# A change to a kernel

A Trainium2 kernel in raw Bass. Each change is traced through the code before it is run; then its result is given, and at the end why.

## The inputs

The reference program's inputs, by name, type and shape:

~~~text
x: float32 [12500, 256]
src: int32 [200000]
dst: int32 [200000]
L0_gnn_eps: float32 [1]
L0_gnn_W1: float32 [256, 512]
L0_gnn_b1: float32 [512]
L0_gnn_W2: float32 [512, 256]
L0_gnn_b2: float32 [256]
L0_gnn_gamma: float32 [256]
L0_gnn_beta: float32 [256]
L0_ffn_gate_w: float32 [256, 8]
L0_ffn_gate_b: float32 [8]
L0_ffn_w1: float32 [8, 256, 1024]
L0_ffn_b1: float32 [8, 1024]
L0_ffn_w2: float32 [8, 1024, 256]
L0_ffn_b2: float32 [8, 256]
~~~

## The kernel

This version passes the check below. Parts that the changes do not touch are left out, as marked.

~~~python
import math
from contextlib import ExitStack
from dataclasses import dataclass
import numpy as np
import concourse.bass as bass
from concourse import mybir
ALU = mybir.AluOpType
ACT = mybir.ActivationFunctionType
AX = mybir.AxisListType
RMAX = bass.bass_isa.ReduceOp.max
F32 = mybir.dt.float32
F16 = mybir.dt.float16
I32 = mybir.dt.int32
P = 128
N = 12500
D = 256
NE = 200000
NX = 8
F = 1024
CAP = -(-5 * N // (4 * NX))
DK = D // P
H1 = 2 * D
H1C = H1 // P
FC = F // P
QT = 4
QN = QT * P
# ... lines 27 to 38 left out
HT = FIRST[NU]
# ... lines 40 to 47 left out
HG = _group
SINGLE = 40 * RG
NG = -(-(ET - HT) // GT)
NIT = -(-NG // RG)
EP = HT + NG * GT
PT = 4
NP = EP // PT
# ... lines 55 to 60 left out
SLOTS = QN * -(-CAP // QN)
SG = SLOTS // QN
ROW = D + 12
R5 = 5
X_SCALE, W_SCALE, MID_SCALE = 2.0 ** 10, 2.0 ** 8, 2.0 ** 4
# ... lines 66 to 71 left out
TILES, MIXED = {}, {}
# ... lines 73 to 98 left out
def walk(engine, stages, count, ring):
    def step(s):
        for stage, lag in stages:
            if 0 <= s - lag < count:
                stage(s - lag, (s - lag) % ring, (s - lag) // ring)
    for s in range(ring):
        step(s)
    with engine.Fori(1, count // ring - 1) as it:
        for j in range(ring):
            for stage, lag in stages:
                stage(it * ring + j - lag, (j - lag) % ring, it if j >= lag else it - 1)
    for s in range(count - ring, count + max(lag for _, lag in stages)):
        step(s)
def wait_count(engine, sem, value, register, step=1):
    if isinstance(value, int):
        engine.wait_ge(sem, value)
    else:
        engine.wait_ge(sem, register)
        engine.reg_add(register, register, step)
def counter(engine, name, start):
    register = engine.alloc_register(name)
    engine.reg_mov(register, start)
    return register
def at(q, n=1):
    return bass.ds(q * n, n)
def kernel_program(nc, x, src, dst, src_tail, dst_tail, eps, W1, b1, W2, b2, gamma, beta, gate_w, gate_b,
                   w1, xb1, w2, xb2, out):
    table = nc.dram_tensor("table", (P, NB, 2 * D), F16, kind="Internal").ap()
# ... lines 127 to 129 left out
    with ExitStack() as whole:
# ... lines 131 to 139 left out
        with ExitStack() as gnn:
# ... lines 141 to 146 left out
            with ExitStack() as edges:
                def lend(name, shape, dt):
                    return edges.enter_context(nc.sbuf_tensor(name, shape, dt))
                words, cols = halves.lend(I32, NG), halves.lend(I32, HG)
# ... lines 151 to 161 left out
                b1s = lend("b1s", [P, H1C], F32)
                b2s = lend("b2s", [P, DK], F32)
                with ExitStack() as signals:
                    norm = stage_norm(nc, signals, x, src, dst, src_tail, dst_tail, eps, b1, b2, gamma, beta, table,
# ... lines 166 to 223 left out
def stage_norm(nc, signals, x, src, dst, src_tail, dst_tail, eps, b1, b2, gamma, beta, table, rows_of, targets,
               ident, epsc, nodes, plan, halves, w1f, w2f, W1s, W2s, b1s, b2s, gam, bet):
    with ExitStack() as ctx:
        def sb(name, shape, dt):
            return ctx.enter_context(nc.sbuf_tensor(name, shape, dt))
        def sem(name):
            return signals.enter_context(nc.semaphore(name))
# ... lines 231 to 243 left out
        ends = sb("n_ends", [P, 2 * NP + 2 * HT], F32)
# ... lines 245 to 256 left out
        high = block[:, 0, 0:HT]
# ... lines 258 to 267 left out
        s_pad, s_src, s_dst, s_w, s_eps = sem("n_pad"), sem("n_src"), sem("n_dst"), sem("n_w"), sem("n_eps_in")
# ... lines 269 to 275 left out
        def norm_sync(sp):
            def load(q, j, rnd):
# ... lines 278 to 288 left out
            sp.dma_start(epsb[:, :], eps.unsqueeze(0).broadcast_to((P, 1))).then_inc(s_eps, 16)
# ... lines 290 to 314 left out
        def norm_gpsimd(pool):
# ... lines 316 to 332 left out
            nc.gpsimd.affine_select(out=ident[:, :], in_=ident[:, :], compare_op=ALU.not_equal, fill=1.0,
                                    base=0, pattern=[[-1, P]], channel_multiplier=1).then_inc(s_id, 1)
            pool.wait_ge(s_ends, 1)
            nc.gpsimd.partition_all_reduce(most[:, :], ends[:, :], P, RMAX).then_inc(s_most, 1)
            pool.wait_ge(s_self, 1)
            pool.wait_ge(s_id, 2)
        def norm_scalar(act):
            with nc.allow_non_contiguous_dma(reason="small vectors"):
                for tile, vector in ((b1s, b1), (b2s, b2), (gam, gamma), (bet, beta)):
                    act.dma_start(tile[:, :], vector.rearrange("(c p) -> p c", p=P)).then_inc(s_w, 16)
            def std(q, j, rnd):
                act.wait_ge(s_var, q + 1)
                nc.scalar.activation(sd[:, j, :], mv[:, j, :, 1], ACT.Sqrt, scale=1.0 / X_SCALE**2,
                                     bias=epsl[:, 0:1]).then_inc(s_std, 1)
            def parts(q, j, rnd):
                act.wait_ge(s_rst, q * 2 + 2)
                for t in range(QT):
                    ins = nc.scalar.activation(nodes[:, at(q), t * D:(t + 1) * D].rearrange("p a d -> p (a d)"),
                                               xin[:, j, t, :], ACT.Identity,
                                               bias=off[:, j, t:t + 1], scale=rsl[:, j, t:t + 1])
# ... lines 353 to 356 left out
                nc.scalar.activation(pair[:, j, :, 0:D], quad_rows(q), ACT.Identity).then_inc(s_hi, 1)
# ... lines 358 to 360 left out
            act.wait_ge(s_w, 64)
        def norm_vector(dve):
# ... lines 363 to 367 left out
            def then(ins):
                link[0] += 1
                ins.then_inc(s_rng, 1)
                dve.wait_ge(s_rng, link[0])
# ... lines 372 to 386 left out
            def norm(q, j, rnd):
                dve.wait_ge(s_std, q + 1)
                nc.vector.reciprocal(rsl[:, j, :], sd[:, j, :]).then_inc(s_rst, 1)
# ... lines 390 to 392 left out
            def low(q, j, rnd):
# ... lines 394 to 398 left out
            def extremes():
# ... lines 400 to 409 left out
                dve.sem_inc(s_ends, 1)
            def sources():
# ... lines 412 to 419 left out
                dve.sem_inc(s_rows, 1)
# ... lines 421 to 493 left out
            def columns():
# ... lines 495 to 514 left out
            dve.sem_inc(s_plan, 1)
        return Norm(norm_sync, norm_gpsimd, norm_scalar, norm_vector, s_tab, s_kept, s_lo, s_self, s_plan, s_id)
def stage_edges(nc, norm, halves, table, rows_of, targets, buf, ident, nodes, plan, stats, w1f, w2f, W1, W2, W1s, W2s, b1s,
                b2s):
    with ExitStack() as ctx:
        def sb(name, shape, dt):
            return ctx.enter_context(nc.sbuf_tensor(name, shape, dt))
        def psum(name, shape, dt):
            return ctx.enter_context(nc.psum_tensor(name, shape, dt))
        def sem(name):
            return ctx.enter_context(nc.semaphore(name))
        OR = 6
        BANKS = 4
# ... lines 528 to 545 left out
        some = sb("e_some", [P, 2, PT], I32)
# ... lines 547 to 549 left out
        product = tally[:, BANKS - 1, :]
        up = psum("e_up", [P, 2, QN], F32)
        s_w = sem("e_w")
# ... lines 553 to 557 left out
        s_hrow, s_turn, s_hT, s_up, s_mid, s_down, s_h2 = (
# ... lines 559 to 579 left out
        def tiles_at(n, r):
            tiles = TILES.get(n, ())
# ... lines 582 to 594 left out
        with nc.Block() as block:
            @block.sync
            def _(sp):
# ... lines 598 to 603 left out
                sp.wait_ge(norm.s_plan, 1)
                with sp.If(general_rounds(sp) > 0):
                    with sp.Fori(0, general_rounds(sp)) as g:
                        sp.wait_ge(s_pfree, g + 1)
                        sp.dma_start(some[:, 0, :], rows_of[:, at(g, PT)]).then_inc(s_pin, 16)
                        sp.dma_start(some[:, 1, :], targets[:, at(g, PT)]).then_inc(s_pin, 16)
# ... lines 610 to 630 left out
            def _(pool):
                norm.gpsimd(pool)
                pool.wait_ge(norm.s_kept, 32)
# ... lines 634 to 643 left out
                pool.wait_ge(norm.s_plan, 1)
                with pool.If(general_rounds(pool) > 0):
                    with pool.Fori(0, general_rounds(pool)):
                        pool.wait_ge(s_pin, pinned)
                        pool.reg_add(pinned, pinned, 32)
                        for t in range(PT):
                            pool.indirect_dma_start(
                                some_rows[:, t, :], None, table.rearrange("p h d -> (p h) d"),
                                bass.IndirectOffsetOnAxis(ap=some[:, 0, t:t + 1], axis=0)).then_inc(s_pgot, 16)
# ... lines 653 to 675 left out
            def _(pe):
                turn = counter(pe, "turn", 1)
                pe.sem_inc(s_pfree, 1)
                pe.wait_ge(s_init, 1)
                pe.wait_ge(norm.s_plan, 1)
                pe.wait_ge(norm.s_id, 2)
                with pe.If(general_rounds(pe) > 0):
                    with pe.Fori(0, general_rounds(pe)) as g:
                        first, end_ = block_range(pe, pe.value_load(ranges_of[0:1, at(g)], min_val=0, max_val=1 << 14))
                        pe.wait_ge(s_pgot, g * (16 * PT) + 16 * PT)
                        with pe.Fori(first, end_):
                            pe.wait_ge(s_phot, turn)
                            pe.wait_ge(s_padd, turn)
# ... lines 689 to 695 left out
                        pe.wait_ge(s_psum, pe.snap(pe.snap(turn) - 1))
                        pe.sem_inc(s_pfree, 1)
                    pe.reg_mov(turn, 1)
                pe.sem_inc(s_tile, OR)
                pe.sem_inc(s_used, 2)
# ... lines 701 to 712 left out
                def gathered(n, r):
# ... lines 714 to 717 left out
                    with pe.Fori(0, left):
                        place = pe.snap(turn) % 2
                        pe.wait_ge(s_hot, turn)
                        pe.wait_ge(s_add, turn)
# ... lines 722 to 728 left out
                    pe.wait_ge(s_sum, turn)
                    pe.sem_inc(s_free, 1)
# ... lines 731 to 745 left out
                def quad(q, width=QN):
# ... lines 747 to 768 left out
                    ins.then_inc(s_down, 1)
                pe.reg_mov(turn, SINGLE + 1)
                pe.wait_ge(s_w, 32)
# ... lines 772 to 785 left out
            def _(act):
                norm.scalar(act)
                act.wait_ge(norm.s_lo, NQ)
                act.wait_ge(norm.s_self, 1)
                for q in range(OWN):
                    nc.scalar.activation(nodes[:, q, :], nodes[:, q, :], ACT.Identity,
                                         scale=plan.selfs[:, 0:1]).then_inc(s_own, 1)
                def blank(u):
# ... lines 794 to 798 left out
                    for i in range(COUNT_ZEROS):
                        a, b = i * ZR * ROW, min((i + 1) * ZR * ROW, HI * CW // 2)
                        nc.scalar.activation(all_counts[:, a:b], zero[:, 0:b - a], ACT.Identity).then_inc(s_blank, 1)
                def quad(q, width=QN):
                    k = ORDER.index(q)
                    act.wait_ge(s_turn, k + 1)
                    nc.scalar.activation(hT[:, :, 0:width], up[:, :, 0:width], ACT.Identity).then_inc(s_hT, 1)
                    for c in range(H1C):
                        act.wait_ge(s_up, k * H1C + (c + 1))
                        nc.scalar.activation(mid[:, c, 0:width], up[:, c % 2, 0:width], ACT.Relu,
                                             bias=b1s[:, c:c + 1]).then_inc(s_mid, 1)
                    act.wait_ge(s_down, k + 1)
                    for c in range(DK):
                        nc.scalar.activation(nodes[:, q, c * QN:c * QN + width], up[:, c, 0:width], ACT.Identity,
                                             bias=b2s[:, c:c + 1]).then_inc(s_h2, 1)
                act.wait_ge(norm.s_plan, 1)
                act.dma_start(W1s[:, :, :], W1.rearrange("(k p) f -> p k f", p=P)).then_inc(s_w, 16)
                act.dma_start(W2s[:, :, :], W2.rearrange("(k p) f -> p k f", p=P)).then_inc(s_w, 16)
# ... lines 817 to 825 left out
            def _(dve):
                norm.vector(dve)
                turn = counter(dve, "turn", 1)
# ... lines 829 to 834 left out
                dve.wait_ge(norm.s_kept, 32)
                dve.wait_ge(s_own, OWN)
                dve.wait_ge(s_own2, NQ - OWN)
                def one_hot(rows, number, place, tiles, s_made):
                    nc.vector.tensor_scalar(rel[:, place, 0:tiles], rows, plan.base[:, block_no(number)], None,
                                            ALU.subtract).then_inc(s_made, 1)
                    dve.wait_ge(s_made, turn)
# ... lines 842 to 845 left out
                def add_sums(place, number):
                    row = blocks_of[:, block_no(number), :].rearrange("p a d -> p (a d)")
                    return nc.vector.scalar_tensor_tensor(out=row, in0=sums[:, place, 0:D], scalar=1.0 / X_SCALE,
                                                          in1=row, op0=ALU.mult, op1=ALU.add)
                dve.sem_inc(s_padd, 1)
                with dve.If(general_rounds(dve) > 0):
                    with dve.Fori(0, general_rounds(dve)) as g:
                        first, end_ = block_range(dve, dve.value_load(ranges_of[0:1, at(g)], min_val=0, max_val=1 << 14))
                        dve.wait_ge(s_pin, g * 32 + 32)
                        nc.vector.tensor_copy(somef[:, :], some[:, 1, :]).then_inc(s_flush, 1)
                        dve.wait_ge(s_flush, g + 1)
                        with dve.Fori(first, end_) as number:
                            one_hot(somef[:, :], dve.snap(number), 0, PT, s_prel).then_inc(s_phot, 1)
                            dve.wait_ge(s_psum, turn)
                            dve.wait_ge(s_padd, turn)
                            add_sums(0, dve.snap(number)).then_inc(s_padd, 1)
                            dve.reg_add(turn, turn, 1)
                    dve.wait_ge(s_padd, turn)
# ... lines 864 to 866 left out
                dve.sem_inc(s_sum, 1)
                dve.sem_inc(s_add, 1)
# ... lines 869 to 871 left out
                def add_window(place, group):
                    for b, mask in ((0, plan.above), (1, plan.below)):
                        row = blocks_of[:, block_no(dve.snap(dve.snap(last) + b)), :].rearrange("p a d -> p (a d)")
# ... lines 875 to 893 left out
                def gathered(n, r):
# ... lines 895 to 898 left out
                    with dve.Fori(0, windows) as window:
# ... lines 900 to 903 left out
                        dve.wait_ge(s_rel, turn)
# ... lines 905 to 908 left out
                        dve.wait_ge(s_sum, turn)
                        dve.wait_ge(s_add, turn)
# ... lines 911 to 914 left out
                def then(ins):
                    flushed[0] += 1
                    ins.then_inc(s_spread, 1)
                    dve.wait_ge(s_spread, flushed[0])
                def one_hots(t):
# ... lines 920 to 922 left out
                    nc.vector.tensor_scalar(tall[:, t % OR, KEY:OH], plan.iota[:, 0:P], plan.low[:, t:t + 1], None,
                                            ALU.is_equal).then_inc(s_tall, 1)
# ... lines 925 to 948 left out
                def spread(u, turns):
# ... lines 950 to 952 left out
                    for half in range(2):
                        for b, mask in ((0, plan.upper), (1, plan.lower)):
                            row = blocks_of[:, block_no(dve.snap(first + b)), :].rearrange("p a d -> p (a d)")
# ... lines 956 to 984 left out
                dve.wait_ge(s_sum, turn)
                dve.wait_ge(s_add, turn)
# ... lines 987 to 1006 left out
def stage_route(nc, signals, x, gate_w, gate_b, buf, out, ident, epsc, nodes, stats, gam, bet, w1, xb1, w2, w1f, w2f,
                b1f, halves):
    with ExitStack() as ctx:
        def sb(name, shape, dt):
            return ctx.enter_context(nc.sbuf_tensor(name, shape, dt))
        def psum(name, shape, dt):
            return ctx.enter_context(nc.psum_tensor(name, shape, dt))
        def sem(name):
            return signals.enter_context(nc.semaphore(name))
# ... lines 1016 to 1018 left out
        scale = sb("r_scale", [P, DK], F32)
# ... lines 1020 to 1030 left out
        row = sb("r_row", [P, R5, QT, ROW], F32)
# ... lines 1032 to 1050 left out
        tiles = sb("r_tiles", [1, 2, NX], I32)
# ... lines 1052 to 1061 left out
        s_w, s_whi, s_split, s_tiles = sem("r_w"), sem("x_whi"), sem("x_split"), sem("x_tiles_s")
# ... lines 1063 to 1071 left out
        def route_sync(sp):
            sp.dma_start(gw[:, :, :], gate_w.rearrange("(k p) e -> p k e", p=P)).then_inc(s_gw, 16)
            sp.dma_start(gb[:, :], gate_b.unsqueeze(0).broadcast_to((P, NX))).then_inc(s_gw, 16)
            load_expert(sp, nc, w1, xb1, w2, w1f, w2f, b1f, 0, s_w)
            def load(q, j, rnd):
# ... lines 1077 to 1084 left out
            def store(q, j, rnd):
                sp.wait_ge(s_x2, q + 1)
                if isinstance(q, int) and q == NQ - 1:
                    sp.dma_start(out[q * QN:q * QN + P, :], row[:, j, 0, 0:D]).then_inc(s_out[j], 16)
                    sp.dma_start(out[q * QN + P:N, :], row[0:N - q * QN - P, j, 1, 0:D]).then_inc(s_out[j], 16)
                else:
                    sp.dma_start(out[at(q, QN), :].rearrange("(t p) d -> p t d", p=P),
                                 row[:, j, :, 0:D]).then_inc(s_out[j], 16)
# ... lines 1093 to 1097 left out
        def route_gpsimd(pool):
            nc.gpsimd.memset(row[:, :, :, D + 3:D + 4], 0.0).then_inc(s_rows, 1)
# ... lines 1100 to 1106 left out
            nc.gpsimd.affine_select(out=tri[:, :], in_=ones[:, :], compare_op=ALU.is_ge, fill=0.0,
                                    base=0, pattern=[[1, P]], channel_multiplier=-1).then_inc(s_tri, 1)
            bound = pool.to_reg(NX * SLOTS - 1)
            def scatter(q, j):
# ... lines 1111 to 1118 left out
        def route_tensor(pe):
            def turn(q, j, rnd):
# ... lines 1121 to 1147 left out
            def counts(q, j, rnd):
# ... lines 1149 to 1154 left out
                for t in range(QT - 1):
                    ins = nc.tensor.matmul(count[:, t + 1:QT, :], ones[:, :],
                                           hot[:, t, :].unsqueeze(1).broadcast_to((P, QT - 1 - t, NX)),
# ... lines 1158 to 1161 left out
            walk(pe, [(turn, 1), (counts, 4), (gate, 3), (turn_back, 2)], NQ, R5)
            pe.wait_ge(s_slot, NQ)
            nc.tensor.matmul(count[:, 0, :], ones[:, :], seen[:, NQ % R5, :], start=True, stop=True).then_inc(s_count, 1)
        def route_scalar(act):
            act.wait_ge(s_bn, 1)
            nc.scalar.activation(bns[:, :], bnv[:, :, 1], ACT.Sqrt, bias=epsc[:, 0:1]).then_inc(s_bnsd, 1)
            act.wait_ge(s_gw, 32)
            nc.scalar.activation(gwh[:, :, :], gw[:, :, :], ACT.Identity, scale=W_SCALE).then_inc(s_gwh, 1)
            act.wait_ge(s_bn, 2)
            def norm(q, j, rnd):
                if not (isinstance(q, int) and q == 0):
                    act.wait_ge(s_turn, q)
                for k in range(DK):
                    ins = nc.scalar.activation(
                        hbn[:, k, :], nodes[:, at(q), k * QN:(k + 1) * QN].rearrange("p a b -> p (a b)"),
                        ACT.Identity, bias=shift[:, k:k + 1], scale=scale[:, k:k + 1])
                ins.then_inc(s_hbn, 1)
            def rows(q, j, rnd):
# ... lines 1180 to 1182 left out
                for t in range(QT):
                    ins = nc.scalar.activation(xn[:, t, :], row[:, j, t, 0:D], ACT.Identity,
                                               bias=row[:, j, t, D + 1:D + 2], scale=row[:, j, t, D:D + 1])
                ins.then_inc(s_xn, 1)
            def std(q, j, rnd):
                act.wait_ge(s_var, q + 1)
                nc.scalar.activation(sd[:, j, :], mv[:, j, :, 1], ACT.Sqrt, bias=epsc[:, 0:1]).then_inc(s_std, 1)
            def columns(q, j, rnd):
# ... lines 1191 to 1193 left out
                nc.scalar.activation(xTh[:, :, :], back[:, :, :], ACT.Identity, scale=X_SCALE).then_inc(s_xT, 1)
            walk(act, [(columns, 3), (rows, 2), (norm, 0), (std, 1)], NQ, R5)
            act.wait_ge(s_w, 48)
            nc.scalar.activation(halves.w1h[:, 0, :, :], w1f[:, :, :], ACT.Identity, scale=W_SCALE)
            nc.scalar.activation(halves.w2h[:, 0, :, :], w2f[:, :, :], ACT.Identity, scale=W_SCALE).then_inc(s_whi, 1)
        def route_vector(dve):
# ... lines 1200 to 1203 left out
            nc.vector.reciprocal(bnr[:, :], bns[:, :]).then_inc(s_node, 1)
            dve.wait_ge(s_node, 1)
            nc.vector.tensor_tensor(scale[:, :], bnr[:, :], gam[:, :], ALU.mult).then_inc(s_node, 1)
            dve.wait_ge(s_node, 2)
            nc.vector.tensor_tensor(ms[:, :], bnv[:, :, 0], scale[:, :], ALU.mult).then_inc(s_node, 1)
# ... lines 1209 to 1211 left out
            nc.vector.scalar_tensor_tensor(out=gwl[:, :, :], in0=gw[:, :, :], scalar=W_SCALE, in1=gwh[:, :, :],
# ... lines 1213 to 1215 left out
            nc.vector.tensor_scalar(pad[:, :], node1[:, :], float(N), SKIP, ALU.is_gt,
# ... lines 1217 to 1222 left out
            stat_seen = counter(dve, "r_stat_seen", R5)
            def add(q, j, rnd):
# ... lines 1225 to 1232 left out
                nc.vector.tensor_tensor(row[:, j, :, 0:D], turned[:, :, :], xin[:, j, :, :],
                                        ALU.add).then_inc(s_x2, 1)
                dve.wait_ge(s_x2, q + 1)
                for t in range(QT):
                    ins = nc.vector.bn_stats(st[:, j, t, :], row[:, j, t, 0:D])
# ... lines 1238 to 1242 left out
            def low_columns(q, j, rnd):
# ... lines 1244 to 1247 left out
            def norm(q, j, rnd):
                dve.wait_ge(s_std, q + 1)
                nc.vector.reciprocal(row[:, j, :, D], sd[:, j, :]).then_inc(s_rstd, 1)
                dve.wait_ge(s_rstd, q * 2 + 1)
                nc.vector.scalar_tensor_tensor(out=row[:, j, :, D + 1], in0=mv[:, j, :, 0], scalar=-1.0,
                                               in1=row[:, j, :, D], op0=ALU.mult, op1=ALU.mult
# ... lines 1254 to 1265 left out
            def route(q, j, rnd):
# ... lines 1267 to 1269 left out
                picked(q, 1, nc.vector.scalar_tensor_tensor(
                    out=lg[:, :, :], in0=logit[:, :, :], scalar=1.0 / (X_SCALE * W_SCALE),
                    in1=gb[:, :].unsqueeze(1).broadcast_to((P, QT, NX)), op0=ALU.mult, op1=ALU.add))
# ... lines 1273 to 1282 left out
                picked(q, 3, nc.vector.tensor_tensor(row[:, j, :, D + 4:ROW], lg[:, :, :],
                                                     mx[:, :].unsqueeze(2).broadcast_to((P, QT, NX)), ALU.subtract))
# ... lines 1285 to 1289 left out
                picked(q, 4, nc.vector.scalar_tensor_tensor(
                    out=cand[:, :, :], in0=row[:, j, :, D + 4:ROW], scalar=0.0,
                    in1=rev[:, :].unsqueeze(1).broadcast_to((P, QT, NX)), op0=ALU.is_ge, op1=ALU.mult))
                if before:
                    placed(p, 4, nc.vector.tensor_scalar(over[:, :], pos[:, :], float(CAP), SKIP, ALU.is_gt, ALU.mult))
# ... lines 1295 to 1301 left out
                picked(q, 6, nc.vector.tensor_tensor(hot[:, :, :], rev[:, :].unsqueeze(1).broadcast_to((P, QT, NX)),
                                                     best[:, :].unsqueeze(2).broadcast_to((P, QT, NX)),
                                                     ALU.is_equal))
                if before:
                    placed(p, 6, nc.vector.tensor_scalar(row[:, i, :, D + 2], node1[:, at(p, QT)], 1.0, None, ALU.mult))
# ... lines 1307 to 1314 left out
            def last_slots(p, i):
# ... lines 1316 to 1323 left out
                placed(p, 4, nc.vector.tensor_scalar(over[:, :], pos[:, :], float(CAP), SKIP, ALU.is_gt, ALU.mult))
                placed(p, 4)
                placed(p, 5, nc.vector.tensor_tensor(slot2[:, :], slot[:, :], over[:, :], ALU.add))
                placed(p, 6, nc.vector.tensor_scalar(row[:, i, :, D + 2], node1[:, at(p, QT)], 1.0, None, ALU.mult))
# ... lines 1328 to 1330 left out
            walk(dve, [(low_columns, 3), (add, 1), (route, 3), (norm, 1)], NQ, R5)
            last_slots(NQ - 1, (NQ - 1) % R5)
            dve.wait_ge(s_count, NQ + 1)
            nc.vector.tensor_scalar(tiles[:, 0, :], count[0:1, 0, :], float(CAP), float(P - 1), ALU.min,
                                    ALU.add).then_inc(s_tiles, 1)
            dve.wait_ge(s_tiles, 1)
            nc.vector.tensor_scalar(tiles[:, 1, :], tiles[:, 0, :], 7, None, ALU.arith_shift_right).then_inc(s_tiles, 1)
            dve.wait_ge(s_tiles, 2)
            nc.vector.scalar_tensor_tensor(out=halves.words[:, :], in0=tiles[:, 1, 1:NX:2], scalar=32.0,
                                           in1=tiles[:, 1, 0:NX:2], op0=ALU.mult, op1=ALU.add).then_inc(s_tiles, 1)
            dve.wait_ge(s_whi, 1)
            nc.vector.tensor_scalar(halves.b1[:, 0, :], b1f[:, :], MID_SCALE, None, ALU.mult)
            nc.vector.scalar_tensor_tensor(out=halves.w1l[:, 0, :, :], in0=w1f[:, :, :], scalar=W_SCALE,
                                           in1=halves.w1h[:, 0, :, :], op0=ALU.mult, op1=ALU.subtract)
            nc.vector.scalar_tensor_tensor(out=halves.w2l[:, 0, :, :], in0=w2f[:, :, :], scalar=W_SCALE,
# ... lines 1346 to 1348 left out
def stage_experts(nc, route, buf, w1, xb1, w2, xb2, out, ident, w1f, w2f, b1f, halves):
    with ExitStack() as ctx:
        def sb(name, shape, dt):
            return ctx.enter_context(nc.sbuf_tensor(name, shape, dt))
        def psum(name, shape, dt):
            return ctx.enter_context(nc.psum_tensor(name, shape, dt))
        def sem(name):
            return ctx.enter_context(nc.semaphore(name))
        NS = NX * SG
        R8 = 2 * SG
# ... lines 1359 to 1364 stand in the diff
        xn = sb("x_xn", [P, QT, D], F32)
        xTh = sb("x_xTh", [P, 2, DK, QN], F16)
        xTl = sb("x_xTl", [P, 2, DK, QN], F16)
        midf = sb("x_midf", [P, MB, QN], F32)
        midh = sb("x_midh", [P, 2, FC, QN], F16)
        midl = sb("x_midl", [P, 2, FC, QN], F16)
        ex = sb("x_ex", [P, QT, NX], F32)
        tot = sb("x_tot", [P, QT], F32)
# ... lines 1373 to 1386 stand in the diff
        s_row = [sem(f"x_row{j}") for j in range(RW)]
        s_scat = [sem(f"x_scat{j}") for j in range(RW)]
        s_w, s_whi, s_split, s_tiles = sem("x_w"), route.s_whi, route.s_split, route.s_tiles
        s_xn, s_turn, s_xT, s_xlo, s_up, s_mid, s_mlo, s_down, s_exp, s_meta, s_yv, s_res = (
            sem("x_xn_s"), sem("x_turn"), sem("x_xT_s"), sem("x_xlo"), sem("x_up_s"), sem("x_mid_s"), sem("x_mlo"),
            sem("x_down_s"), sem("x_exp"), sem("x_meta"), sem("x_yv"), sem("x_res_s"))
        def expert(j, rnd):
            return rnd * 2 + j // SG
        def tile_counts(engine):
            word = engine.alloc_register("round_word")
            engine.wait_ge(s_tiles, 3)
# ... lines 1398 to 1417 stand in the diff
            def _(sp):
                route.sync(sp)
                def weights(s, j, rnd):
                    e = expert(j, rnd)
                    if j % SG or (isinstance(s, int) and e + 1 >= NX):
                        return
                    if isinstance(s, int) and e == 0:
                        sp.wait_ge(s_split, 1)
                    else:
                        sp.wait_ge(s_res, e * SG)
                    fetch(e + 1, (j // SG + 1) % 2)
                def fetch(e, h):
                    load_expert(sp, nc, w1, xb1, w2, w1f, w2f, b1f, e, s_w)
                    bias(e, h)
                def bias(e, h):
                    sp.dma_start(b2s[:, h, :], xb2[at(e), :].broadcast_to((P, D))).then_inc(s_w, 16)
                def load(s, j, rnd):
                    if not (isinstance(s, int) and s < RW):
                        sp.wait_ge(s_res, s - RW + 1)
# ... lines 1437 to 1472 stand in the diff
                            ).then_inc(s_scat[j], 16)
                    wait_count(pool, s_res, s + 1, ready)
# ... lines 1475 to 1482 stand in the diff
            def _(pe):
                route.tensor(pe)
                take, branch = tile_counts(pe)
                ups = pe.alloc_register("ups_word")
                downs = pe.alloc_register("downs_word")
                def turn(s, j, rnd):
                    pe.wait_ge(s_xn, s + 1)
                    if not (isinstance(s, int) and s == 0):
# ... lines 1491 to 1496 left out
                def product_up(s, j, rnd):
                    h = j // SG
                    def work(tiles):
                        pe.wait_ge(s_split, expert(j, rnd) + 1)
                        pe.wait_ge(s_xlo, s + 1)
                        for c in range(FC):
                            cols = slice(c * P, (c + 1) * P)
                            if not (isinstance(s, int) and s == 0 and c < MB):
                                pe.wait_ge(s_mid, s * FC + c + 1 - MB)
                            passes = [(w, x, k) for k in range(DK) for w, x in ((w1h, xTh), (w1h, xTl), (w1l, xTh))]
                            for n, (w, x, k) in enumerate(passes):
                                ins = nc.tensor.matmul(up[:, c % MB, 0:tiles * P], w[:, h, k, cols],
                                                       x[:, j % 2, k, 0:tiles * P],
                                                       start=(n == 0), stop=(n == len(passes) - 1))
                            ins.then_inc(s_up, 1)
                    def skip():
# ... lines 1513 to 1525 stand in the diff
                                      for m, w in ((midh, w2h), (midh, w2l), (midl, w2h))]
                            for n, (m, w, k) in enumerate(passes):
                                ins = nc.tensor.matmul(down[:, t, :], m[:, j % 2, k, rows], w[:, h, k, :],
                                                       start=(n == 0), stop=(n == len(passes) - 1))
                        ins.then_inc(s_down, 1)
                    def skip():
# ... lines 1532 to 1539 stand in the diff
                take, branch = tile_counts(act)
                mids = act.alloc_register("mids_word")
                def columns(s, j, rnd):
                    act.wait_ge(s_turn, s + 1)
                    if not (isinstance(s, int) and s < 2):
                        act.wait_ge(s_up, s * FC - FC)
                    nc.scalar.activation(xTh[:, j % 2, :, :], turned[:, :, :], ACT.Identity,
                                         scale=X_SCALE).then_inc(s_xT, 1)
# ... lines 1548 to 1558 stand in the diff
                        for c in range(FC):
# ... lines 1560 to 1574 stand in the diff
                        return
                    if not (isinstance(s, int) and e == 1):
                        act.wait_ge(s_down, (e - 1) * SG)
                    high_weights(e, (j // SG + 1) % 2)
                def high_weights(e, h):
                    act.wait_ge(s_w, e * 64 + 16)
# ... lines 1581 to 1592 stand in the diff
                        dve.wait_ge(s_turn, s)
                    for t in range(QT):
                        ins = nc.vector.tensor_scalar(xn[:, t, :], row[:, j, t, 0:D], row[:, j, t, D:D + 1],
                                                      row[:, j, t, D + 1:D + 2], ALU.mult, ALU.add)
                    ins.then_inc(s_xn, 1)
                def split(s, j, rnd):
                    e = expert(j, rnd) + 1
                    if j % SG or (isinstance(s, int) and e >= NX):
                        return
                    low_weights(e, (j // SG + 1) % 2)
                def low_weights(e, h):
                    dve.wait_ge(s_whi, e + 1)
                    nc.vector.tensor_scalar(b1s[:, h, :], b1f[:, :], MID_SCALE, None, ALU.mult)
                    nc.vector.scalar_tensor_tensor(out=w1l[:, h, :, :], in0=w1f[:, :, :], scalar=W_SCALE,
                                                   in1=w1h[:, h, :, :], op0=ALU.mult, op1=ALU.subtract)
                    nc.vector.scalar_tensor_tensor(out=w2l[:, h, :, :], in0=w2f[:, :, :], scalar=W_SCALE,
                                                   in1=w2h[:, h, :, :], op0=ALU.mult, op1=ALU.subtract
                                                   ).then_inc(s_split, 1)
                def low_columns(s, j, rnd):
                    dve.wait_ge(s_xT, s + 1)
                    nc.vector.scalar_tensor_tensor(out=xTl[:, j % 2, :, :], in0=turned[:, :, :], scalar=X_SCALE,
                                                   in1=xTh[:, j % 2, :, :], op0=ALU.mult, op1=ALU.subtract
                                                   ).then_inc(s_xlo, 1)
                def meta(s, j, rnd):
                    dve.wait_ge(s_exp, s + 1)
                    if not (isinstance(s, int) and s < RW):
                        dve.wait_ge(s_scat[j], rnd * (16 * QT))
# ... lines 1620 to 1663 stand in the diff
    from concourse.bass_utils import run_bass_kernel_spmd
    def edge_tiles(a):
        a = np.asarray(a)
        return np.ascontiguousarray(a[:EFULL * P].reshape(EFULL, P).T), np.ascontiguousarray(a[EFULL * P:, None])
    src_full, src_tail = edge_tiles(src)
    dst_full, dst_tail = edge_tiles(dst)
    arrays = {
        "x": x, "src": src_full, "dst": dst_full, "src_tail": src_tail, "dst_tail": dst_tail, "eps": L0_gnn_eps,
        "W1": L0_gnn_W1, "b1": L0_gnn_b1, "W2": L0_gnn_W2, "b2": L0_gnn_b2, "gamma": L0_gnn_gamma,
# ... lines 1673 to 1676 left out
    ins, aps = {}, {}
# ... lines 1678 to 1684 left out
~~~

## The check

Each version is built for the chip and then run in the instruction-level simulator with its race detector on. The run must end, and the outputs must be finite and agree with the reference within bounds. A version can fail by a data race, a semaphore race, a deadlock, NaN or inf, wrong values, a read of memory that it has not written, or a refusal by the build. The simulator fills memory that was never written with NaN and refuses most reads of bytes that still belong to an earlier tile.

## Change 1, to the kernel above

~~~diff
--- before.py
+++ after.py
@@ -1359,6 +1359,7 @@
         RR = 4
         RW = R8
         MB = 4
+        GUARD, META = 6, 5
         w1h, w1l, w2h, w2l, b1s, words = halves.w1h, halves.w1l, halves.w2h, halves.w2l, halves.b1, halves.words
         b2s = sb("x_b2s", [P, 2, D], F32)
         row = sb("x_row", [P, RW, QT, ROW], F32)
@@ -1373,14 +1374,15 @@
         prob = sb("x_prob", [P, RW, QT], F32)
         gone = sb("x_gone", [P, QT], F32)
         nodei = sb("x_nodei", [P, RW, QT], I32)
-        yb = sb("x_yb", [P, QT, D], F32)
+        share = sb("x_share", [P, RW, QT], F32)
+        b2p = sb("x_b2p", [P, 2, QT, D], F32)
         y = sb("x_y", [P, QT, D], F32)
         up1 = sb("x_up1", [P, QT, D], F32)
         dn1 = sb("x_dn1", [P, QT, D], F32)
         fine = sb("x_fine", [P, QT, D], I32)
         res = sb("x_res", [P, RR, QT, D], F32)
         still = sb("x_still", [16, D], F32)
-        s_still = sem("x_still_s")
+        s_still, s_b2p = sem("x_still_s"), sem("x_b2p_s")
         turned = psum("x_turned", [P, DK, QN], F32)
         up = psum("x_up", [P, MB, QN], F32)
         down = psum("x_down", [P, QT, D], F32)
@@ -1398,20 +1400,20 @@
             def take(s, j, rnd):
                 if j == 0:
                     engine.reg_mov(word, engine.value_load(words[0:1, at(rnd)], min_val=0, max_val=1023))
-            def branch(own, j, work, skip, narrow=False):
+            def branch(own, j, work, skip, steps=1):
                 if j == 0:
                     engine.reg_mov(own, word)
                 used = engine.snap(engine.snap(own) % 32) if j < SG else engine.snap(engine.snap(own) // 32)
-                with engine.If(used > j % SG * QT):
-                    if narrow:
-                        with engine.If(used > j % SG * QT + QT // 2):
-                            work(QT)
-                        with engine.Else():
-                            work(QT // 2)
-                    else:
-                        work()
-                with engine.Else():
-                    skip()
+                base = j % SG * QT
+                def between(low, high):
+                    if high - low == 1:
+                        return work(high * QT // steps) if high else skip()
+                    middle = (low + high + 1) // 2
+                    with engine.If(used > base + (middle - 1) * QT // steps):
+                        between(middle, high)
+                    with engine.Else():
+                        between(low, middle)
+                between(-1, steps)
             return take, branch
         with nc.Block() as block:
             @block.sync
@@ -1437,36 +1439,38 @@
                     sp.dma_start(row[:, j, :, :],
                                  buf[at(s, QN), :].rearrange("(t p) d -> p t d", p=P)).then_inc(s_row[j], 16)
                 bias(0, 0)
-                walk(sp, [(load, 0), (weights, 3)], NS, R8)
+                walk(sp, [(load, 0), (weights, 4)], NS, R8)
             @block.gpsimd
             def _(pool):
                 route.gpsimd(pool)
-                ready = counter(pool, "x_ready", R8 + 1 - 3)
+                ready = counter(pool, "x_ready", R8 + 1 - 4)
                 take, branch = tile_counts(pool)
                 lows = pool.alloc_register("lows_word")
                 sent = pool.alloc_register("sent_word")
                 bound = pool.to_reg(N - 1)
                 def low_hidden(s, j, rnd):
-                    def work():
+                    def work(tiles):
+                        cols = slice(0, tiles * P)
                         if not (isinstance(s, int) and s < 2):
                             pool.wait_ge(s_down, s - 1)
                         for c in range(FC):
                             pool.wait_ge(s_mid, s * FC + c + 1)
-                            nc.gpsimd.tensor_tensor(midl[:, j % 2, c, :], midf[:, c % MB, :], midh[:, j % 2, c, :],
+                            nc.gpsimd.tensor_tensor(midl[:, j % 2, c, cols], midf[:, c % MB, cols], midh[:, j % 2, c, cols],
                                                     ALU.subtract).then_inc(s_mlo, 1)
                     def skip():
                         if not (isinstance(s, int) and s == 0):
                             pool.wait_ge(s_mlo, s * FC)
                         pool.sem_inc(s_mlo, FC)
-                    branch(lows, j, work, skip)
+                    branch(lows, j, work, skip, 2)
                 def scatter(s, j, rnd):
-                    def work():
-                        for t in range(QT):
+                    def work(tiles):
+                        for t in range(tiles):
                             pool.indirect_dma_start(
                                 out, bass.IndirectOffsetOnAxis(ap=nodei[:, j, t:t + 1], axis=0),
                                 res[:, j % RR, t, :], None, bounds_check=bound, oob_is_err=False).then_inc(s_scat[j], 16)
-                    def skip():
-                        for t in range(QT):
+                        skip(tiles)
+                    def skip(tiles=0):
+                        for t in range(tiles, QT):
                             pool.indirect_dma_start(
                                 out, bass.IndirectOffsetOnAxis(ap=nodei[0:16, j, t:t + 1], axis=0),
                                 still[:, :], None, bounds_check=bound, oob_is_err=False
@@ -1475,8 +1479,9 @@
                     branch(sent, j, work, skip)
                 pool.wait_ge(s_row[0], 16)
                 nc.gpsimd.memset(still[:, :], 0.0).then_inc(s_still, 1)
-                pool.wait_ge(s_still, 1)
-                walk(pool, [(take, 0), (low_hidden, 1), (scatter, 3)], NS, R8)
+                nc.gpsimd.memset(res[:, :, :, :], 0.0).then_inc(s_still, 1)
+                pool.wait_ge(s_still, 2)
+                walk(pool, [(take, 0), (low_hidden, 2), (scatter, 4)], NS, R8)
                 for j in range(RW):
                     pool.wait_ge(s_scat[j], 16 * QT * (NS // RW))
             @block.tensor
@@ -1513,13 +1518,13 @@
                         if not (isinstance(s, int) and s == 0):
                             pe.wait_ge(s_up, s * FC)
                         pe.sem_inc(s_up, FC)
-                    branch(ups, j, work, skip, narrow=True)
+                    branch(ups, j, work, skip, QT)
                 def product_down(s, j, rnd):
                     h = j // SG
                     def work(tiles):
                         pe.wait_ge(s_mlo, s * FC + FC)
                         if not (isinstance(s, int) and s == 0):
-                            pe.wait_ge(s_yv, s * 7 - 6)
+                            pe.wait_ge(s_yv, (s - 1) * GUARD + 1)
                         for t in range(tiles):
                             rows = slice(t * P, (t + 1) * P)
                             passes = [(m, w, k) for k in range(FC)
@@ -1532,8 +1537,8 @@
                         if not (isinstance(s, int) and s == 0):
                             pe.wait_ge(s_down, s)
                         pe.sem_inc(s_down, 1)
-                    branch(downs, j, work, skip, narrow=True)
-                walk(pe, [(take, 0), (turn, 0), (product_up, 1), (product_down, 2)], NS, R8)
+                    branch(downs, j, work, skip, QT)
+                walk(pe, [(take, 0), (turn, 1), (product_up, 2), (product_down, 3)], NS, R8)
             @block.scalar
             def _(act):
                 route.scalar(act)
@@ -1548,11 +1553,12 @@
                 def expo(s, j, rnd):
                     act.wait_ge(s_row[j], rnd * 16 + 16)
                     if not (isinstance(s, int) and s == 0):
-                        act.wait_ge(s_meta, s * 3)
+                        act.wait_ge(s_meta, s * META)
                     nc.scalar.activation(ex[:, :, :], row[:, j, :, D + 4:ROW], ACT.Exp).then_inc(s_exp, 1)
                 def hidden(s, j, rnd):
                     h = j // SG
-                    def work():
+                    def work(tiles):
+                        cols = slice(0, tiles * P)
                         if not (isinstance(s, int) and s < 2):
                             act.wait_ge(s_down, s - 1)
                         act.wait_ge(s_split, expert(j, rnd) + 1)
@@ -1560,15 +1566,25 @@
                             act.wait_ge(s_up, s * FC + c + 1)
                             if not (isinstance(s, int) and s == 0 and c < MB):
                                 act.wait_ge(s_mlo, s * FC + c + 1 - MB)
-                            for m in (midf[:, c % MB, :], midh[:, j % 2, c, :]):
-                                ins = nc.scalar.activation(m, up[:, c % MB, :], ACT.Relu, bias=b1s[:, h, c:c + 1],
+                            for m in (midf[:, c % MB, cols], midh[:, j % 2, c, cols]):
+                                ins = nc.scalar.activation(m, up[:, c % MB, cols], ACT.Relu, bias=b1s[:, h, c:c + 1],
                                                            scale=MID_SCALE / (X_SCALE * W_SCALE))
                             ins.then_inc(s_mid, 1)
+                        act.wait_ge(s_w, expert(j, rnd) * 64 + 16)
+                        act.wait_ge(s_meta, s * META + META)
+                        if not (isinstance(s, int) and s < 2):
+                            act.wait_ge(s_yv, (s - 2) * GUARD + 1)
+                        for t in range(QT):
+                            ins = nc.scalar.activation(b2p[:, j % 2, t, :], b2s[:, h, :], ACT.Identity,
+                                                       scale=prob[:, j, t:t + 1])
+                        ins.then_inc(s_b2p, 1)
                     def skip():
                         if not (isinstance(s, int) and s == 0):
                             act.wait_ge(s_mid, s * FC)
+                            act.wait_ge(s_b2p, s)
                         act.sem_inc(s_mid, FC)
-                    branch(mids, j, work, skip)
+                        act.sem_inc(s_b2p, 1)
+                    branch(mids, j, work, skip, 2)
                 def split(s, j, rnd):
                     e = expert(j, rnd) + 1
                     if j % SG or (isinstance(s, int) and e >= NX):
@@ -1581,12 +1597,13 @@
                     nc.scalar.activation(w1h[:, h, :, :], w1f[:, :, :], ACT.Identity, scale=W_SCALE)
                     nc.scalar.activation(w2h[:, h, :, :], w2f[:, :, :], ACT.Identity, scale=W_SCALE
                                          ).then_inc(s_whi, 1)
-                walk(act, [(take, 0), (expo, 0), (columns, 0), (hidden, 1), (split, 3)], NS, R8)
+                walk(act, [(take, 0), (expo, 0), (columns, 1), (hidden, 2), (split, 4)], NS, R8)
             @block.vector
             def _(dve):
                 route.vector(dve)
                 take, branch = tile_counts(dve)
                 ends = dve.alloc_register("ends_word")
+                firsts = dve.alloc_register("firsts_word")
                 def norm(s, j, rnd):
                     dve.wait_ge(s_row[j], rnd * 16 + 16)
                     if not (isinstance(s, int) and s == 0):
@@ -1620,44 +1637,60 @@
                     nc.vector.tensor_reduce(tot[:, :], ex[:, :, :], AX.X, ALU.add).then_inc(s_meta, 1)
                     nc.vector.tensor_scalar(gone[:, :], row[:, j, :, D + 2], 0.5, SKIP, ALU.is_lt,
                                             ALU.mult).then_inc(s_meta, 1)
-                    dve.wait_ge(s_meta, s * 3 + 2)
-                    nc.vector.reciprocal(prob[:, j, :], tot[:, :])
+                    dve.wait_ge(s_meta, s * META + 2)
+                    nc.vector.reciprocal(prob[:, j, :], tot[:, :]).then_inc(s_meta, 1)
                     nc.vector.scalar_tensor_tensor(out=nodei[:, j, :], in0=row[:, j, :, D + 2], scalar=-1.0,
                                                    in1=gone[:, :], op0=ALU.add, op1=ALU.add).then_inc(s_meta, 1)
-                guard_seen = counter(dve, "x_guard_seen", (R8 - 3) * 7 + 6)
+                    dve.wait_ge(s_meta, s * META + 3)
+                    nc.vector.tensor_scalar(share[:, j, :], prob[:, j, :], 1.0 / (MID_SCALE * W_SCALE), None,
+                                            ALU.mult).then_inc(s_meta, 1)
+                made_seen = counter(dve, "x_made_seen", (R8 - 4) * GUARD + 1)
+                guard_seen = counter(dve, "x_guard_seen", (R8 - 4) * GUARD + 5)
+                def product(s, j, rnd):
+                    def work(tiles):
+                        dve.wait_ge(s_down, s + 1)
+                        dve.wait_ge(s_b2p, s + 1)
+                        if not (isinstance(s, int) and s == 0):
+                            dve.wait_ge(s_res, s)
+                        for t in range(tiles):
+                            ins = nc.vector.scalar_tensor_tensor(out=y[:, t, :], in0=down[:, t, :], scalar=share[:, j, t:t + 1],
+                                                                 in1=b2p[:, j % 2, t, :], op0=ALU.mult, op1=ALU.add)
+                        ins.then_inc(s_yv, 1)
+                    def skip():
+                        if not (isinstance(s, int) and s == 0):
+                            dve.wait_ge(s_yv, s * GUARD)
+                        dve.sem_inc(s_yv, 1)
+                    branch(firsts, j, work, skip)
                 def finish(s, j, rnd):
                     r = j % RR
                     def then(k, ins):
                         ins.then_inc(s_yv, 1)
-                        dve.wait_ge(s_yv, s * 7 + k)
-                    def work():
-                        dve.wait_ge(s_down, s + 1)
-                        dve.wait_ge(s_w, expert(j, rnd) * 64 + 16)
-                        then(1, nc.vector.scalar_tensor_tensor(
-                            out=yb[:, :, :], in0=down[:, :, :], scalar=1.0 / (MID_SCALE * W_SCALE),
-                            in1=b2s[:, j // SG, :].unsqueeze(1).broadcast_to((P, QT, D)), op0=ALU.mult, op1=ALU.add))
-                        then(2, nc.vector.tensor_tensor(y[:, :, :], yb[:, :, :],
-                                                        prob[:, j, :].unsqueeze(2).broadcast_to((P, QT, D)), ALU.mult))
-                        nc.vector.tensor_scalar(up1[:, :, :], y[:, :, :], 0.0, 1e4, ALU.is_gt, ALU.mult).then_inc(s_yv, 1)
-                        nc.vector.tensor_scalar(dn1[:, :, :], y[:, :, :], 0.0, -1e4, ALU.is_lt, ALU.mult).then_inc(s_yv, 1)
-                        then(5, nc.vector.tensor_scalar(fine[:, :, :], y[:, :, :], 0.0, 0.0, ALU.mult, ALU.is_equal))
-                        nc.vector.tensor_tensor(up1[:, :, :], up1[:, :, :], dn1[:, :, :], ALU.add).then_inc(s_yv, 1)
-                        wait_count(dve, s_yv, s * 7 + 6, guard_seen, 7)
-                        then(7, nc.vector.copy_predicated(up1[:, :, :], fine[:, :, :], y[:, :, :]))
+                        dve.wait_ge(s_yv, s * GUARD + k)
+                    def work(tiles):
+                        some = slice(0, tiles)
+                        if isinstance(s, int) and s < RR:
+                            dve.wait_ge(s_still, 2)
+                        wait_count(dve, s_yv, s * GUARD + 1, made_seen, GUARD)
+                        nc.vector.tensor_scalar(up1[:, some, :], y[:, some, :], 0.0, 1e4, ALU.is_gt, ALU.mult).then_inc(s_yv, 1)
+                        nc.vector.tensor_scalar(dn1[:, some, :], y[:, some, :], 0.0, -1e4, ALU.is_lt, ALU.mult).then_inc(s_yv, 1)
+                        then(4, nc.vector.tensor_scalar(fine[:, some, :], y[:, some, :], 0.0, 0.0, ALU.mult, ALU.is_equal))
+                        nc.vector.tensor_tensor(up1[:, some, :], up1[:, some, :], dn1[:, some, :], ALU.add).then_inc(s_yv, 1)
+                        wait_count(dve, s_yv, s * GUARD + 5, guard_seen, GUARD)
+                        then(6, nc.vector.copy_predicated(up1[:, some, :], fine[:, some, :], y[:, some, :]))
                         if not (isinstance(s, int) and s < RR):
                             dve.wait_ge(s_scat[(j - RR) % RW], (rnd + j // RR) * (16 * QT))
-                        nc.vector.tensor_tensor(res[:, r, :, :], up1[:, :, :], row[:, j, :, 0:D],
+                        nc.vector.tensor_tensor(res[:, r, some, :], up1[:, some, :], row[:, j, some, 0:D],
                                                 ALU.add).then_inc(s_res, 1)
                     def skip():
                         if not isinstance(s, int):
-                            dve.reg_add(guard_seen, guard_seen, 7)
+                            dve.reg_add(made_seen, made_seen, GUARD)
+                            dve.reg_add(guard_seen, guard_seen, GUARD)
                         if not (isinstance(s, int) and s == 0):
-                            dve.wait_ge(s_yv, s * 7)
                             dve.wait_ge(s_res, s)
-                        dve.sem_inc(s_yv, 7)
+                        dve.sem_inc(s_yv, GUARD - 1)
                         dve.sem_inc(s_res, 1)
-                    branch(ends, j, work, skip)
-                walk(dve, [(take, 0), (norm, 0), (meta, 0), (split, 4), (finish, 3), (low_columns, 0)], NS, R8)
+                    branch(ends, j, work, skip, 2)
+                walk(dve, [(take, 0), (product, 4), (low_columns, 1), (norm, 0), (meta, 0), (split, 5), (finish, 4)], NS, R8)
 def kernel(x, src, dst, L0_gnn_eps, L0_gnn_W1, L0_gnn_b1, L0_gnn_W2, L0_gnn_b2, L0_gnn_gamma, L0_gnn_beta,
            L0_ffn_gate_w, L0_ffn_gate_b, L0_ffn_w1, L0_ffn_b1, L0_ffn_w2, L0_ffn_b2):
     import concourse.bacc as bacc
~~~

### Trace

1. Hunks in order.
 - GUARD = 6 and META = 5 are added; `share`, `b2p` and `s_b2p` are added; `yb` goes.
 - `branch` becomes a binary tree `between(-1, steps)`.
 - sync `weights` lag moves 3→4; pool lags become 2 and 4, `ready` starts at `R8 + 1 - 4`, and `res` gets a memset.
 - PE uses QT steps, `s_yv` target `(s - 1) * GUARD + 1`, lags 1, 2, 3.
 - ScalarE: `expo` target is META, `hidden` is narrowed by `cols`, it writes `b2p`, and lags are 1, 2, 4.
 - VectorE: `meta` makes 5 increments; `product` is split off `finish`; lags are 4, 1, 0, 0, 5, 4.

2. Constants. CAP = 1954, SLOTS = 2048, SG = 4, NS = 32, R8 = RW = 8. `walk` runs steps 0..7, `Fori(1, 3)`, then statics. The first register-driven `finish` and `scatter` have s = 4. `made_seen` starts at 4*6+1 = 25, `guard_seen` at 29 and `ready` at 5, which equal s*6+1, s*6+5 and s+1. `skip` advances both VectorE registers when s is not an int. These counts match.

3. `branch` by hand, v = used - base.
 - steps = 1: middle = 0, test `used > base - 4`. So v >= -3 gives work(4), else skip.
 - steps = 2: v >= 1 gives work(4); v = 0 or -1 gives work(2); lower skips.
 - steps = 4: v >= 3 gives 4, v = 2 gives 3, v = 1 gives 2, v = 0 gives 1, negative skips.
 The tree tests one level too low, so every engine does at least the work needed. No real tile is dropped. The negative constants need a signed comparison, which the printed lines do not settle; `used` itself is 0..16.

4. Do the engines disagree harmfully? v = -1: PE skips with `pe.sem_inc(s_up, FC)` after `s_up >= s*FC`; ScalarE still reads `up` for 2 tiles, stale but written. PE's next `product_up` waits `s_mid >= (s+1)*8 - 3`, so bank 0 was already read for c = 0 and 4. Pool does the same 2 tiles, so `s_mlo` agrees. PE `product_down` skips and increments `s_down`; `product` reads old finite `down`. PE's next write waits `s_yv >= s*6+1`. Closed.

5. v = 0: PE writes columns 0:128, ScalarE reads 0:256, the rest stale from earlier steps. PE's down tiles never exceed ScalarE's columns. `finish` does 2 tiles, `scatter` sends 4. The surplus rows carry `nodei` out of bounds, as empty slots did in the passing skip path, which also scattered `nodei`. `res` was cleared by the memset, so no unwritten bytes are read.

6. v = -2 or -3: `product` works while `finish` skips, and `finish.skip` has no `s_yv` wait before `dve.sem_inc(s_yv, GUARD - 1)`. Could the +5 meet PE's `s*6+1` before the product increments? In steady steps `low_columns`, `norm` and `meta` lie between, and `meta` waits for its own later instructions on `s_meta`; the Trainium skill says the VectorE queue is strict FIFO. So the product has finished. In the tail, s = 29..31, nothing lies between. It would need expert 7 with 5, 6, 9 or 10 tiles at the matching quad; the mean count is 1562, 13 tiles. After s = 31 no PE or ScalarE wait remains on that value. Open only for s = 29 and 30, with an unusually thin expert 7.

7. `s_yv` per step in full work: product 1, up1 2, dn1 3, fine 4, add 5, copy 6. Waits are 1, 4, 5, 6. Skip gives 1 + 5. `product(s+1)` waits `s_res >= s+1`, so `y` is not overwritten under `finish`. Good.

8. `meta`: reduce 1, gone 2, reciprocal 3, nodei 4, share 5. Waits at +2 and +3 cover `tot`, `gone` and `prob`. `expo` waits s*5, after the previous reduce. ScalarE waits s*5+5 before reading `prob`. `meta(s+8)` rewrites `prob[j]` after `product(s)`, which waited `s_b2p >= s+1`. ScalarE works only where product works, so this holds in every branch.

9. `b2p[j % 2]` at s waits `s_yv >= (s-2)*6+1`, the product two steps back. For s < 2 there is no prior reader. `b2s`: ScalarE waits `s_w >= e*64+16`. Fetch e+1 overwrites the half of expert e-1 after `s_res >= 4e`; finish(4e-1) follows product(4e-1), which follows `b2p`. Closed.

10. Weights. Fetch e+1 overwrites `w1f` after finish(4e-1), VectorE step 4e+3; `low_weights(e)` is at step 4e+1, earlier in FIFO order. `high_weights(e)` is ScalarE step 4e, before `hidden(4e)` at 4e+2. Sync step 4e+4 needs VectorE step 4e+3. No cycle.

11. Deadlock over a middle step k. PE does turn(k-1), up(k-2), down(k-3); down(k-3) needs product(k-4), which is VectorE step k's first stage and needs down(k-4) from PE step k-1. VectorE then waits for xT(k-1), which needs turn(k-1), PE's first stage of step k. ScalarE hidden(k-2) needs product(k-4), also first. Putting `product` before `low_columns` is safe, since its inputs come from step k-1. Pool scatter(k-4) needs finish(k-4), which needs scatter(k-8). The chain moves.

12. `xTh` at s waits `s_up >= (s-1)*8`, product_up(s-2). Fine. The `res` memset overlays possible route memory, but pool waits `s_tiles >= 3` in `tile_counts` and `s_row[0] >= 16`; what remains in route writes only `halves`. `finish` with s < 4 waits `s_still >= 2`; later ones follow pool's scatters.

13. Operand checks. `b2p` is SBUF written by ScalarE with a [P,1] scale. `product` has one PSUM input, `down`, with `share` and `b2p` in SBUF, legal by the Trainium skill's PSUM page. GpSimd touches only SBUF. Space grows by 8192 + 128 - 4096 bytes per partition.

14. Weighing. The tree wastes work but stays a superset of what is needed; its one weak spot, step 6, needs a rare tile count near the tail. The signed comparison is unsettled. The riskiest new access is PE overwriting `down` under `product`, closed by `pe.wait_ge(s_yv, (s - 1) * GUARD + 1)`. The forecast is a pass.

Verdict before the run: it passes the check (chance of passing: 66 in 100).

### Result

The version passed the check. It also gave the right result on a Trainium2 chip.

## Why change 1 passed

A near version read memory that it had not written, or went out of bounds:

~~~text
RuntimeError: Attempt to read data for sbuf tensor x_res (id: 110) accessed memory that's potentially conflicting with
  - r_row (line 1011, 
~~~

From that version to this one:

~~~diff
--- before.py
+++ after.py
@@ -1480,5 +1480,6 @@
                 pool.wait_ge(s_row[0], 16)
                 nc.gpsimd.memset(still[:, :], 0.0).then_inc(s_still, 1)
-                pool.wait_ge(s_still, 1)
+                nc.gpsimd.memset(res[:, :, :, :], 0.0).then_inc(s_still, 1)
+                pool.wait_ge(s_still, 2)
                 walk(pool, [(take, 0), (low_hidden, 2), (scatter, 4)], NS, R8)
                 for j in range(RW):
@@ -1668,4 +1669,6 @@
                     def work(tiles):
                         some = slice(0, tiles)
+                        if isinstance(s, int) and s < RR:
+                            dve.wait_ge(s_still, 2)
                         wait_count(dve, s_yv, s * GUARD + 1, made_seen, GUARD)
                         nc.vector.tensor_scalar(up1[:, some, :], y[:, some, :], 0.0, 1e4, ALU.is_gt, ALU.mult).then_inc(s_yv, 1)
~~~

The weak place is `res`. The new `branch` gives `finish` (2 steps) 2 tiles for used minus base of 0 or -1 and nothing at -2 or -3. `scatter` (1 step) still sends all 4 tiles down to -3. So `scatter` can read rows of `res` that `finish` never wrote in that slot's first use.

The line that keeps this right is `nc.gpsimd.memset(res[:, :, :, :], 0.0).then_inc(s_still, 1)`. The pool's `pool.wait_ge(s_still, 2)` before its `walk` orders the memset before every scatter. In `finish`, `dve.wait_ge(s_still, 2)` for `s < RR` orders the memset before the first real results. Later `s` wait on `s_scat`, which only rises after the pool has passed its own wait.

The near version lacks exactly the memset and these waits. Its message names a read of `x_res` that conflicts with `r_row`, the routing stage's buffer. The reading instruction is not named, but the indirect DMA in `scatter` is the only printed instruction that reads `res`. The rule, that most reads of bytes still belonging to an earlier tile are refused, is the checker's, given with the check and shown by the message.

The narrowing itself drops no real row: every engine's tile count is at least used minus base, capped at 4. Surplus rows go to `nodei` values expected to be out of bounds; the filling of `buf` is left out.

The trace in hindsight. The forecast was right. Steps 5 and 12 decided it: narrow `finish`, 4-tile scatter, memset and waits.

One false detail, step 6: "5, 6, 9 or 10 tiles". For s = 29 and 30, which it leaves open, the counts are 1, 2, 5 and 6; 9 and 10 belong to s = 31. Its doubt closes from the code: where `finish` skips at -2 or -3, the next quad of expert 7 is at -6 or -7, so PE and ScalarE both skip and neither waits on `s_yv`.

Step 3's signed doubt is settled by the pass: with an unsigned compare `used > base - 4` would fail at base 0 and drop real products. Steps 5 and 12 rested partly on left-out lines, for the contents of `buf` and the remaining route work.

To carry over. When a producer is narrowed to fewer tiles while its consumer still reads the full width, check the first use of each ring slot: who wrote the surplus part under that name, and what orders that write with both the consumer and the first real producer.
